# A change to a kernel

A Trainium2 kernel in raw Bass. Each change is traced through the code before it is run; then its result is given, and at the end why.

## The inputs

From the reference program:

~~~python
kernel_name = 'mk_lm_tower_d1_tok_ids512_r4_5c5a82'
~~~

The reference program's inputs, by name, type and shape:

~~~text
x: int32 [16, 512]
L0_tok_W: float32 [128, 50257]
L0_attn_W1: float32 [128, 10]
L0_attn_W2: float32 [10, 128]
L0_ffn_router_w1: float32 [128, 128]
L0_ffn_router_b1: float32 [128]
L0_ffn_router_w2: float32 [8, 128]
L0_ffn_router_b2: float32 [8]
L0_ffn_norm_s_w: float32 [128]
L0_ffn_norm_s_b: float32 [128]
L0_ffn_norm_t_w: float32 [128]
L0_ffn_norm_t_b: float32 [128]
L0_ffn_sp_in_w: float32 [4, 384, 128]
L0_ffn_sp_in_b: float32 [4, 384]
L0_ffn_sp_out_w: float32 [4, 128, 128]
L0_ffn_sp_out_b: float32 [4, 128]
L0_ffn_tq_w: float32 [4, 128, 128]
L0_ffn_tq_b: float32 [4, 128]
L0_ffn_tk_w: float32 [4, 128, 128]
L0_ffn_tk_b: float32 [4, 128]
L0_ffn_tv_w: float32 [4, 128, 128]
L0_ffn_tv_b: float32 [4, 128]
L0_ffn_tp_w: float32 [4, 128, 128]
L0_ffn_tp_b: float32 [4, 128]
L0_ffn_cross_in_w: float32 [384, 128]
L0_ffn_cross_in_b: float32 [384]
L0_ffn_cross_out_w: float32 [128, 128]
L0_ffn_cross_out_b: float32 [128]
L0_ffn_norm_mlp_w: float32 [128]
L0_ffn_norm_mlp_b: float32 [128]
L0_ffn_mlp_w1: float32 [512, 128]
L0_ffn_mlp_b1: float32 [512]
L0_ffn_mlp_w2: float32 [128, 512]
L0_ffn_mlp_b2: float32 [128]
~~~

## The kernel

This version passes the check below. Parts that the changes do not touch are left out, as marked.

~~~python
from contextlib import ExitStack
import concourse.bass as bass
from concourse import mybir
ALU = mybir.AluOpType
ACT = mybir.ActivationFunctionType
AX_X = mybir.AxisListType.X
F32 = mybir.dt.float32
BF16 = mybir.dt.bfloat16
I32 = mybir.dt.int32
U32 = mybir.dt.uint32
P = 128
B, T = 16, 512
NB = T // P
H, HD = 8, 16
K = 4
F = 4 * P
NPART = 3
Q_PARTS = (0, 0, 0, 1, 1, 2)
K_PARTS = (0, 1, 2, 0, 1, 0)
NPROD = len(Q_PARTS)
RA = NPROD * HD
RB = RA + NPART
GQ = H // 4
EPS = 1e-5
SCALE = HD ** -0.5
SCALE_D = 512.0 ** -0.5
# ... lines 27 to 29 left out
TILES = H * NB
# ... lines 31 to 40 left out
def exists(b):
    return not isinstance(b, int) or 0 <= b < B
def desk_count(i):
    n = 3
    for j in range(i):
        n += sum(exists(j + DESK_BATCH[u]) for s in DESK for u in s)
# ... lines 47 to 49 left out
def desk_use(name, b):
    if name[0] in "qkv" and name[1] == "S" and isinstance(b, int) and b == 0:
# ... lines 52 to 54 left out
    at = order.index(name)
    if isinstance(i, int):
        return desk_count(i) + sum(exists(i + DESK_BATCH[u]) for u in order[:at])
    return DESK_FIRST + DESK_USES * (i - STEADY[0]) + at
def unit_no(kind, b):
    if kind == "C":
        return 3 * B - 1 if isinstance(b, int) and b == B - 1 else 3 * b + 4
    if isinstance(b, int) and b == 0:
        return "ST".index(kind)
    return 3 * b - 1 + "ST".index(kind)
def ring_place(kind, b, n, ring):
    steady = {"S": -1, "T": 0, "C": 4}
    u = unit_no(kind, b) if isinstance(b, int) else steady[kind] % 3
    assert 3 * TILES % ring == 0
    return (TILES * u + n) % ring
def at_least(eng, sem, value):
    if not isinstance(value, int) or value > 0:
        eng.wait_ge(sem, value)
def program(nc, x_ids, table, w12, router_w1, router_b1, router_w2, router_b2, norms, s_in, s_out, t_in, t_out,
            c_in, c_out, c_bias, mlp_w1, mlp_b1, mlp_w2, mlp_b2, out):
    out_v = out.rearrange("b (n p) d -> b p n d", p=P)
    with ExitStack() as ctx:
        ident = ctx.enter_context(nc.sbuf_tensor("ident", [P, P], F32))
        low = ctx.enter_context(nc.sbuf_tensor("low", [P, 1], F32))
        high = ctx.enter_context(nc.sbuf_tensor("high", [P, 1], F32))
        eps_t = ctx.enter_context(nc.sbuf_tensor("eps_t", [P, NB], F32))
        minus_half = ctx.enter_context(nc.sbuf_tensor("minus_half", [P, NB], F32))
        norm_cols = ctx.enter_context(nc.sbuf_tensor("norm_cols", [P, 6], F32))
        expert = ctx.enter_context(nc.sbuf_tensor("expert", [1, 2 * B], I32))
        X = ctx.enter_context(nc.sbuf_tensor("X", [P, B * NB, P + 2], F32))
        xhatT = ctx.enter_context(nc.sbuf_tensor("xhatT", [P, B, T], F32))
        psum = ctx.enter_context(nc.psum_tensor("psum", [P, 8, 512], F32))
        scrap = ctx.enter_context(nc.sbuf_tensor("scrap", [1, 1], F32))
        shared = (scrap, ident, low, high, eps_t, minus_half, norm_cols, expert, X, xhatT, psum)
# ... lines 89 to 91 left out
def settle(nc, scrap):
    nc.vector.memset(scrap[:], 0.0)
def tokens(tile, b, n):
    return tile[:, bass.ds(NB * b + n, 1), 0:P].rearrange("p o d -> p (o d)")
def embed_and_mix(nc, shared, x_ids, table, w12, router_w1, router_b1, router_w2, router_b2, norms, out_v):
    scrap, ident, low, high, eps_t, minus_half, norm_cols, expert, X, xhatT, psum = shared
    with ExitStack() as ctx:
        def sb(name, shape, dt=F32):
            return ctx.enter_context(nc.sbuf_tensor(name, shape, dt))
        def sem(name):
            return ctx.enter_context(nc.semaphore(name))
        ids = sb("ids", [P, B * NB], I32)
        w12_t = sb("w12_t", [P, 64])
        rw1 = sb("rw1", [P, P])
        rb1 = sb("rb1", [P, 1])
        rw2 = sb("rw2", [P, 2 * K])
        rb2 = sb("rb2", [B, 2 * K])
        place = sb("place", [B, K])
        mean_col = sb("mean_col", [P, 1])
# ... lines 111 to 130 stand in the diff
        rl = sb("rl", [B, 2 * K])
        rsc = sb("rsc", [B, 8])
        rex = sb("rex", [B, 2 * K])
# ... lines 134 to 157 stand in the diff
        recip = sem("recip")
        h2_ready = sem("h2_ready")
        h2_saved = sem("h2_saved")
        six2, stats2, var2, rstd2 = sem("six2"), sem("stats2"), sem("var2"), sem("rstd2")
        x_ready = sem("x_ready")
        x_stored = sem("x_stored")
        six3, stats3, var3, rstd3 = sem("six3"), sem("stats3"), sem("var3"), sem("rstd3")
        xh_ready = sem("xh_ready")
        turned2 = sem("turned2")
        xhatT_kept = sem("xhatT_kept")
# ... lines 168 to 175 stand in the diff
                sp.dma_start(ids[:], x_ids).then_inc(loaded, 16)
                sp.dma_start(w12_t[:], w12).then_inc(loaded, 16)
                sp.dma_start(rw1[:], router_w1).then_inc(loaded, 16)
                sp.dma_start(rb1[:], router_b1).then_inc(loaded, 16)
# ... lines 180 to 194 stand in the diff
                                 h[:, bass.ds(NB * b, NB), :]).then_inc(h2_saved, 16)
                sp.wait_ge(r_dve, 10)
                sp.dma_start(expert[:], rid_i[:]).then_inc(expert_in, 16)
                sp.wait_ge(h2_saved, 16 * B)
                sp.wait_ge(expert_in, 16)
            @block.gpsimd
            def _(pool):
                nc.gpsimd.memset(ident[:], 0.0)
                nc.gpsimd.memset(mean_col[:], 1.0 / T)
                nc.gpsimd.memset(eps_t[:], EPS)
                nc.gpsimd.memset(minus_half[:], -0.5)
                nc.gpsimd.iota(place[:], pattern=[[1, K]], base=-K, channel_multiplier=0,
                               allow_small_or_imprecise_dtypes=True).then_inc(consts, 1)
                pool.wait_ge(consts, 1)
                nc.gpsimd.affine_select(out=ident[:], in_=ident[:], compare_op=ALU.not_equal, fill=1.0, base=0,
                                        pattern=[[-1, P]], channel_multiplier=1).then_inc(consts, 1)
                pool.wait_ge(loaded, 16 * LOADS)
                def fetch(b):
                    if b >= 2:
                        pool.wait_ge(got[b % 2], 64 * (b // 2))
                    for n in range(NB):
                        nc.gpsimd.indirect_dma_start(
# ... lines 217 to 238 stand in the diff
                    dve.wait_ge(six_ready, b + 1)
                    settle(nc, scrap)
# ... lines 241 to 249 stand in the diff
                nc.vector.memset(ksd[RA:RA + 32, :, :], 1.0)
                dve.wait_ge(consts, 2)
                nc.vector.tensor_reduce(high[:], ident[:].rearrange("p (j r) -> p j r", r=32)[:, :, HD:32],
# ... lines 253 to 323 stand in the diff
                nc.vector.tensor_tensor(rl[:], psum[0:B, 1, 0:2 * K], rb2[:], ALU.add).then_inc(r_dve, 1)
                dve.wait_ge(r_dve, 2)
                nc.vector.tensor_reduce(rsc[:, 0:1], rl[:], AX_X, ALU.max).then_inc(r_dve, 1)
                dve.wait_ge(r_dve, 3)
                nc.vector.tensor_scalar(rsc[:, 1:2], rsc[:, 0:1], -1.0, None, ALU.mult).then_inc(r_dve, 1)
                dve.wait_ge(r_act, 2)
                nc.vector.reciprocal(rsc[:, 3:4], rsc[:, 2:3]).then_inc(r_dve, 1)
                dve.wait_ge(r_dve, 5)
                nc.vector.tensor_scalar(rl[:], rex[:], rsc[:, 3:4], None, ALU.mult).then_inc(r_dve, 1)
                dve.wait_ge(r_dve, 6)
                nc.vector.tensor_reduce(rsc[:, 4:6], rl[:].rearrange("b (a k) -> b a k", a=2), AX_X, ALU.max)\
                    .then_inc(r_dve, 1)
                dve.wait_ge(r_dve, 7)
                for a in range(2):
                    last = nc.vector.scalar_tensor_tensor(out=rpen[:, K * a:K * a + K], in0=rl[:, K * a:K * a + K],
                                                          scalar=rsc[:, 4 + a:5 + a], in1=place[:],
                                                          op0=ALU.is_ge, op1=ALU.mult)
                last.then_inc(r_dve, 1)
                dve.wait_ge(r_dve, 8)
                nc.vector.tensor_reduce(rid[:], rpen[:].rearrange("b (a k) -> b a k", a=2), AX_X, ALU.min)\
                    .then_inc(r_dve, 1)
                dve.wait_ge(r_dve, 9)
# ... lines 346 to 385 stand in the diff
                nc.scalar.activation(rex[:], rl[:], ACT.Exp, bias=rsc[:, 1:2], accum_out=rsc[:, 2:3]).then_inc(r_act, 1)
            @block.tensor
# ... lines 388 to 442 stand in the diff
                    at_least(pe, xhatT_kept, b)
# ... lines 444 to 454 stand in the diff
                pe.wait_ge(r_act, 1)
                nc.tensor.matmul(psum[0:B, 1, 0:2 * K], rh[:], rw2[:], start=True, stop=True).then_inc(r_pe, 1)
def attend(nc, shared, s_in, s_out, t_in, t_out, c_in, c_out, c_bias):
    scrap, ident, low, high, eps_t, minus_half, norm_cols, expert, X, xhatT, psum = shared
    with ExitStack() as ctx:
        def sb(name, shape, dt=F32):
            return ctx.enter_context(nc.sbuf_tensor(name, shape, dt))
        def sem(name):
            return ctx.enter_context(nc.semaphore(name))
        KINDS = "STC"
# ... lines 465 to 473 left out
        mx = {k: sb(f"mx_{k}", [P, TILES]) for k in KINDS}
# ... lines 475 to 481 left out
        rem = [sb(f"rem_{c}", [P, T]) for c in "qk"]
        parts = [sb(f"parts_{c}", [P, NPART, T], BF16) for c in "qk"]
        ng = sb("ng2", [TILES, P])
        ng_r = sb("ng2_r", [TILES, P])
        ng_p = sb("ng2_p", [TILES, NPART, P], BF16)
        probs = sb("probs2", [P, 2, 4, T])
# ... lines 488 to 508 left out
        rows_in = {k: sem(f"rows_in_{k}") for k in KINDS}
        scored = sem("scored2")
        reduced = sem("reduced2")
        neg_step = sem("neg_step2")
        logits_in = sem("logits_in2")
        exped = sem("exped2")
        summed = sem("summed2")
# ... lines 516 to 519 left out
        recip = sem("recip2")
        o_ready = sem("o_ready")
        x_biased = sem("x_biased")
        LOGITS, SUMS, DESK_BANK = RL, RL + RC, RL + RC + 1
        desk = psum[:, DESK_BANK, :]
        sums = psum[:, SUMS, :]
        def affine_no(i, slot):
            if isinstance(i, int) and i == B:
                return 3 * (B - 1) + 2
            return 3 * i + 1 + slot if not isinstance(i, int) or i else 1 + slot
        def input_no(name, b):
            if name == "xres":
                return affine_no(b + 1, 0)
            if isinstance(b, int) and b == 0:
# ... lines 534 to 539 left out
        def before(kind, b):
            if kind == "T":
                return "S", b
            if kind == "C":
                return ("C", b - 1) if isinstance(b, int) and b == B - 1 else ("T", b + 1)
            if isinstance(b, int) and b < 2:
# ... lines 546 to 548 left out
            return P * (tile // 4 % NB) if kind == "T" else 0
        def whole_loop(eng, slot_program):
# ... lines 551 to 554 left out
            with eng.Fori(STEADY[0], STEADY[1]) as i:
# ... lines 556 to 561 left out
        with nc.Block() as block:
            @block.sync
            def _(sp):
                for tile, source in ((w_in["C"], c_in), (w_out["C"], c_out), (ob, c_bias)):
                    sp.dma_start(tile[:], source).then_inc(w_fixed, 16)
                def weights(kind, b, tile, packs, done, use):
# ... lines 568 to 572 left out
                    sp.dma_start(tile[:], packs[bass.ds(e, 1), :, :].rearrange("o p n -> p (o n)")).then_inc(done, 16)
                def stack(kind, b):
                    if exists(b):
                        if not isinstance(b, int) or b >= 1:
                            sp.wait_ge(logits_in, TILES * (unit_no(kind, b - 1) + 1))
                        for c, (tile, order) in enumerate(((qs[kind], Q_PARTS), (ks[kind], K_PARTS))):
                            sp.wait_ge(lo_done, 2 * unit_no(kind, b) + c + 1)
                            sp.wait_ge(mid_done, 2 * unit_no(kind, b) + c + 1)
                            for g in range(NPROD):
                                sp.dma_start(tile[HD * g:HD * g + HD, :, :],
                                             parts[c][:, order[g], :]).then_inc(stack_in[kind], 16)
                def slot_program(i, slot):
                    (kn, bn), _, (kb, bb), _ = units(i, slot)
                    if exists(bb):
                        sp.wait_ge(neg_step, 5 * (unit_no(kb, bb) + 1))
                        for k in range(NPART):
                            sp.dma_start(qs[kb][RA + k:RA + k + 1, :, :].rearrange("o h (n t) -> o (h n) t", t=P),
                                         ng_p[:, k, :]).then_inc(rows_in[kb], 16)
# ... lines 591 to 602 left out
            def _(pool):
# ... lines 604 to 613 left out
                def affine(to, b, norm, name):
                    number = input_no(name, b)
                    at_least(pool, affine_done, number)
                    w, s = (norm_cols[:, c:c + 1].broadcast_to([P, T]) for c in (2 * norm, 2 * norm + 1))
                    nc.gpsimd.tensor_tensor(scaled[:], xhatT[:, bass.ds(b, 1), :].rearrange("p o t -> p (o t)"), w,
                                            ALU.mult).then_inc(scaled_in, 1)
                    pool.wait_ge(scaled_in, number + 1)
                    nc.gpsimd.tensor_tensor(to[:], scaled[:], s, ALU.add).then_inc(affine_done, 1)
# ... lines 622 to 633 left out
                def slot_program(i, slot):
# ... lines 635 to 644 left out
                    if exists(bo):
                        u = unit_no(ko, bo)
                        pool.wait_ge(recip, u + 1)
                        at_least(pool, desk_full, (desk_use("o" + before(ko, bo)[0], before(ko, bo)[1]) + 1)
                                 if before(ko, bo) else 0)
                        nc.gpsimd.tensor_tensor(oT[:], u_all[:], s_recip[:], ALU.mult).then_inc(o_ready, 1)
# ... lines 651 to 662 left out
            def _(dve):
                for k in KINDS:
                    nc.vector.memset(ks[k][RA:P, :, :], 1.0)
                nc.vector.tensor_copy(ident_bf[:], ident[:]).then_inc(consts, 1)
                dve.wait_ge(ones_in, 1)
                def reduce(kind, b, n):
                    u = unit_no(kind, b)
                    dve.wait_ge(scored, TILES * u + n + 1)
                    last_key = P * (n % NB + 1) if kind == "T" else T
                    nc.vector.tensor_reduce(mx[kind][:, n:n + 1], psum[:, ring_place(kind, b, n, RL), 0:last_key], AX_X, ALU.max)\
                        .then_inc(reduced, 1)
                def negate(kind, b):
                    u = unit_no(kind, b)
                    dve.wait_ge(desk_full, desk_use("m" + kind, b) + 1)
                    nc.vector.tensor_scalar(ng[:], desk[0:TILES, 0:P], -1.0, None, ALU.mult).then_inc(desk_free, 1)
                    dve.wait_ge(desk_free, desk_use("m" + kind, b) + 1)
                    if before(kind, b):
                        pk, pb = before(kind, b)
                        dve.wait_ge(rows_in[pk], 16 * NPART * (pb + 1))
                    nc.vector.tensor_copy(ng_p[:, 0, :], ng[:]).then_inc(neg_step, 1)
                    dve.wait_ge(neg_step, 5 * u + 1)
                    nc.vector.tensor_tensor(ng_r[:], ng[:], ng_p[:, 0, :], ALU.subtract).then_inc(neg_step, 1)
                    dve.wait_ge(neg_step, 5 * u + 2)
                    nc.vector.tensor_copy(ng_p[:, 1, :], ng_r[:]).then_inc(neg_step, 1)
                    dve.wait_ge(neg_step, 5 * u + 3)
                    nc.vector.tensor_tensor(ng_p[:, 2, :], ng_r[:], ng_p[:, 1, :], ALU.subtract).then_inc(neg_step, 2)
# ... lines 689 to 717 left out
                def slot_program(i, slot):
                    (kn, bn), (ka, ba), (kb, bb), (ko, bo) = units(i, slot)
                    for n in range(TILES):
# ... lines 721 to 726 left out
                        if exists(bo):
                            if n == 12:
                                merge(ko, bo)
                            if n == 26 and ko == "T":
                                at = desk_use("oT", bo)
# ... lines 732 to 735 left out
                                nc.vector.scalar_tensor_tensor(out=t_outT[:], in0=desk, scalar=w_out["T"][:, O_B:O_B + 1],
                                                               in1=xres[:], op0=ALU.add, op1=ALU.add)\
# ... lines 738 to 747 left out
            def _(act):
# ... lines 749 to 766 left out
                def exponential(kind, b, n):
# ... lines 768 to 772 left out
                    nc.scalar.activation(probs[:, n // 4 % 2, n % 4, t0:T], psum[:, LOGITS + ring_place(kind, b, n, RC), t0:T], ACT.Exp,
                                         scale=SCALE).then_inc(exped, 1)
                def reciprocal(kind, b):
                    u = unit_no(kind, b)
                    act.wait_ge(swapped, u + 1)
                    nc.scalar.activation(s_log[:], s_right[:], ACT.Ln).then_inc(logged, 1)
                    act.wait_ge(logged, u + 1)
                    at_least(act, o_ready, u)
                    nc.scalar.activation(s_recip[:], s_log[:], ACT.Exp, scale=-1.0).then_inc(recip, 1)
# ... lines 782 to 819 left out
            def _(pe):
# ... lines 821 to 823 left out
                def project(kind, b, c):
                    if not exists(b):
                        return
                    source = {"S": xn, "T": xt, "C": t_outT if c else s_outT}[kind]
# ... lines 828 to 856 left out
                def logits(kind, b, n):
                    u = unit_no(kind, b)
                    if n == 0:
                        pe.wait_ge(rows_in[kind], 16 * NPART * (b + 1))
                    at_least(pe, exped, TILES * u + n - RC + 1)
                    hd, s, t0 = n // 16 * 4 + n % 4, n // 4 % NB, first_key(kind, n)
                    bank = LOGITS + ring_place(kind, b, n, RC)
                    last = nc.tensor.matmul(psum[:, bank, t0:T], ks[kind][0:RB, hd, P * s:P * s + P],
                                            qs[kind][0:RB, hd, t0:T], start=True, stop=True)
                    if kind == "T":
                        last = nc.tensor.matmul(psum[:, bank, t0:t0 + P], ident_bf[:], mask_col[:],
                                                start=False, stop=True, skip_group_check=True)
                    last.then_inc(logits_in, 1)
# ... lines 870 to 924 left out
def feed_forward(nc, shared, mlp_w1, mlp_b1, mlp_w2, mlp_b2, out_v):
    scrap, ident, low, high, eps_t, minus_half, norm_cols, expert, X, xhatT, psum = shared
    with ExitStack() as ctx:
        def sb(name, shape, dt=F32):
            return ctx.enter_context(nc.sbuf_tensor(name, shape, dt))
        def sem(name):
            return ctx.enter_context(nc.semaphore(name))
# ... lines 932 to 935 left out
        six = sb("six3", [P, NB, 6])
        mv = sb("mv3", [P, NB, 2])
        vare = sb("vare3", [P, NB])
        rstd = sb("rstd3_t", [P, NB])
        xs = sb("xs3", [P, NB, P])
# ... lines 941 to 947 left out
        six_r, stats, var, root = sem("six_r"), sem("stats_r"), sem("var_r"), sem("root_r")
# ... lines 949 to 953 left out
        TURN, DOWN = 0, 5
        with nc.Block() as block:
            @block.sync
            def _(sp):
                for tile, source in ((w1, mlp_w1), (b1, mlp_b1), (w2, mlp_w2), (b2, mlp_b2)):
                    sp.dma_start(tile[:], source).then_inc(loaded, 16)
                def fetch(b, odd):
                    sp.dma_start(h2[:, odd, :, :], out_v[bass.ds(b, 1), :, :, :].rearrange("b p n d -> p (b n) d"))\
                        .then_inc(h2_in[odd], 16)
# ... lines 963 to 999 left out
            def _(dve):
                def normalise(b):
                    for n in range(NB):
                        last = nc.vector.bn_stats(six[:, n, :], tokens(X, b, n))
                    last.then_inc(six_r, 1)
                    dve.wait_ge(six_r, b + 1)
                    settle(nc, scrap)
                    for n in range(NB):
                        last = nc.vector.bn_aggr(mv[:, n, :], six[:, n, :])
                    last.then_inc(stats, 1)
                    dve.wait_ge(stats, b + 1)
                    dve.wait_ge(root, b + 1)
                    at_least(dve, turned, b)
                    for n in range(NB):
                        last = nc.vector.tensor_scalar(xs[:, n, :], tokens(X, b, n), mv[:, n, 0:1], rstd[:, n:n + 1],
                                                       ALU.subtract, ALU.mult)
                    last.then_inc(normed, 1)
# ... lines 1017 to 1053 left out
            def _(pe):
                pe.wait_ge(loaded, 64)
                def turn(b):
                    pe.wait_ge(normed, b + 1)
                    at_least(pe, hT_ready, b)
                    for n in range(NB):
                        last = nc.tensor.transpose(psum[:, TURN, P * n:P * n + P], xs[:, n, :], ident[:])
                    last.then_inc(turned, 1)
# ... lines 1062 to 1134 left out
~~~

## The check

Each version is built for the chip and then run in the instruction-level simulator with its race detector on. The run must end, and the outputs must be finite and agree with the reference within bounds. A version can fail by a data race, a semaphore race, a deadlock, NaN or inf, wrong values, a read of memory that it has not written, or a refusal by the build. The simulator fills memory that was never written with NaN and refuses most reads of bytes that still belong to an earlier tile.

## Change 1, to the kernel above

~~~diff
--- before.py
+++ after.py
@@ -111,20 +111,24 @@
         h = sb("h", [P, B * NB, P])
         six = sb("six", [P, NB, 6])
         mv = sb("mv", [P, NB, 2])
+        std = sb("std", [P, NB])
+        rstd = sb("rstd", [P, NB])
+        mv2 = sb("mv2", [P, 2, NB, 2])
+        rstd2_t = sb("rstd2_t", [P, 2, NB])
+        mv3 = sb("mv3_t", [P, NB, 2])
+        rstd3_t = sb("rstd3_1", [P, NB])
         vare = sb("vare", [P, NB])
-        rstd = sb("rstd", [P, NB])
-        xs = sb("xs", [P, NB, P])
+        xs = sb("xs", [P, 2, NB, P])
         xh = sb("xh", [P, NB, P])
         xT = sb("xT", [P, T])
-        lr_r = sb("lr_r", [64, T])
         parts = sb("parts", [64, NPART, B, T], BF16)
         qsd = sb("qsd", [P, B, T], BF16)
         ksd = sb("ksd", [P, B, T], BF16)
         mx = sb("mx", [P, B * NB])
-        ng = sb("ng", [B * NB, P])
-        ng_r = sb("ng_r", [B * NB, P])
-        ng_p = sb("ng_p", [B * NB, NPART, P], BF16)
-        probs = sb("probs", [P, NB, T])
+        ng = sb("ng", [B * NB // 2, 2, P])
+        ng_r = sb("ng_r", [B * NB // 2, 2, P])
+        ng_p = sb("ng_p", [B * NB // 2, 2, NPART, P], BF16)
+        probs = sb("probs", [P, 2, NB, T])
         rsum = sb("rsum", [P, NB])
         pooled = sb("pooled", [P, B])
         rh = sb("rh", [P, B])
@@ -134,24 +138,23 @@
         rpen = sb("rpen", [B, 2 * K])
         rid = sb("rid", [B, 2])
         rid_i = sb("rid_i", [B, 2], I32)
-        lr = xhatT[0:64, :, :]
+        rem = xhatT[0:64, :, :]
         loaded = sem("loaded")
         consts = sem("consts")
         halves = sem("halves")
         got = [sem("got0"), sem("got1")]
-        six1, stats1, var1, rstd1 = sem("six1"), sem("stats1"), sem("var1"), sem("rstd1")
+        six1, stats1, std1, rstd1 = sem("six1"), sem("stats1"), sem("std1"), sem("rstd1")
         normed1 = sem("normed1")
-        x_kept = sem("x_kept")
         turned1 = sem("turned1")
         xT_ready = sem("xT_ready")
         lr_ready = sem("lr_ready")
-        lr_f32, lr_hi, lr_rem, lr_mid, lr_lo = (sem(n) for n in ("lr_f32", "lr_hi", "lr_rem", "lr_mid", "lr_lo"))
+        lr_hi, lr_rem, lr_mid, lr_lo = (sem(n) for n in ("lr_hi", "lr_rem", "lr_mid", "lr_lo"))
         stacked = sem("stacked")
         scored = sem("scored")
         reduced = sem("reduced")
         max_turned = sem("max_turned")
         neg_step = sem("neg_step")
-        rows_in = sem("rows_in")
+        rows_in = [sem("rows_in0"), sem("rows_in1")]
         logits_in = sem("logits_in")
         exped = sem("exped")
         summed = sem("summed")
@@ -168,8 +171,19 @@
         pooled_in = sem("pooled_in")
         r_pe, r_act, r_dve = sem("r_pe"), sem("r_act"), sem("r_dve")
         expert_in = sem("expert_in")
-        TURN, LR, POOLED = 6, 5, 7
+        MAXIMA, LR, TURN, POOLED = 4, 5, 6, 7
         LOADS = 7
+        LO_LAG, SCORE_LAG, MAX_LAG = 4, 5, 6
+        def halves_of_pairs(eng, body, peeled, steady, last):
+            for pair in range(peeled):
+                body(2 * pair, 0)
+                body(2 * pair + 1, 1)
+            with eng.Fori(peeled, steady) as pair:
+                body(2 * pair, 0)
+                body(2 * pair + 1, 1)
+            for pair in range(steady, last):
+                body(2 * pair, 0)
+                body(2 * pair + 1, 1)
         with nc.Block() as block:
             @block.sync
             def _(sp):
@@ -180,15 +194,24 @@
                 sp.dma_start(rw2[:], router_w2).then_inc(loaded, 16)
                 sp.dma_start(rb2[:], router_b2).then_inc(loaded, 16)
                 sp.dma_start(norm_cols[:], norms).then_inc(loaded, 16)
-                sp.wait_ge(lr_lo, B)
-                for g in range(NPROD):
-                    sp.dma_start(qsd[HD * g:HD * g + HD, :, :], parts[0:HD, Q_PARTS[g], :, :]).then_inc(stacked, 16)
-                    sp.dma_start(ksd[HD * g:HD * g + HD, :, :],
-                                 parts[32:32 + HD, K_PARTS[g], :, :]).then_inc(stacked, 16)
-                sp.wait_ge(neg_step, 5)
-                for k in range(NPART):
-                    sp.dma_start(qsd[RA + k:RA + k + 1, :, :].rearrange("o b (n t) -> o (b n) t", t=P),
-                                 ng_p[:, k, :]).then_inc(rows_in, 16)
+                def stack(pair):
+                    sp.wait_ge(lr_lo, 2 * pair + 2)
+                    at_least(sp, stacked, 16 * 2 * NPROD * pair)
+                    both = bass.ds(2 * pair, 2)
+                    for g in range(NPROD):
+                        sp.dma_start(qsd[HD * g:HD * g + HD, both, :], parts[0:HD, Q_PARTS[g], both, :])\
+                            .then_inc(stacked, 16)
+                        sp.dma_start(ksd[HD * g:HD * g + HD, both, :], parts[32:32 + HD, K_PARTS[g], both, :])\
+                            .then_inc(stacked, 16)
+                stack(0)
+                with sp.Fori(1, B // 2) as pair:
+                    stack(pair)
+                for half in range(2):
+                    sp.wait_ge(neg_step, 5 * half + 5)
+                    for k in range(NPART):
+                        sp.dma_start(qsd[RA + k:RA + k + 1, B // 2 * half:B // 2 * half + B // 2, :]
+                                     .rearrange("o b (n t) -> o (b n) t", t=P), ng_p[:, half, k, :])\
+                            .then_inc(rows_in[half], 16)
                 with sp.Fori(0, B) as b:
                     sp.wait_ge(h2_ready, b + 1)
                     sp.dma_start(out_v[bass.ds(b, 1), :, :, :].rearrange("b p n d -> p (b n) d"),
@@ -217,22 +240,29 @@
                             h[:, NB * b + n, :], None, table,
                             bass.IndirectOffsetOnAxis(ap=ids[:, NB * b + n:NB * b + n + 1].bitcast(U32), axis=0),
                         ).then_inc(got[b % 2], 16)
-                def root(b, stats, var, done):
-                    pool.wait_ge(stats, b + 1)
+                def low_part(b):
+                    pool.wait_ge(lr_mid, b + 1)
+                    nc.gpsimd.tensor_tensor(parts[:, 2, b, :], rem[:, b, :], parts[:, 1, b, :], ALU.subtract)\
+                        .then_inc(lr_lo, 1)
+                for b in range(B + LO_LAG):
+                    if exists(b):
+                        fetch(b)
+                    if exists(b - LO_LAG):
+                        low_part(b - LO_LAG)
+                def root(stats, var, done, number, mv, rstd):
+                    pool.wait_ge(stats, number + 1)
                     nc.gpsimd.tensor_tensor(vare[:], mv[:, :, 1], eps_t[:], ALU.add).then_inc(var, 1)
-                    pool.wait_ge(var, b + 1)
-                    nc.gpsimd.tensor_tensor(rstd[:], vare[:], minus_half[:], ALU.pow).then_inc(done, 1)
-                for b in range(B + 1):
-                    if b < B:
-                        fetch(b)
-                    if b >= 1:
-                        root(b - 1, stats1, var1, rstd1)
-                with pool.Fori(0, B) as b:
-                    root(b, stats2, var2, rstd2)
-                    root(b, stats3, var3, rstd3)
+                    pool.wait_ge(var, number + 1)
+                    nc.gpsimd.tensor_tensor(rstd, vare[:], minus_half[:], ALU.pow).then_inc(done, 1)
+                def roots(b, odd):
+                    if exists(b):
+                        root(stats2, var2, rstd2, b, mv2[:, odd, :, :], rstd2_t[:, odd, :])
+                    if exists(b - 1):
+                        root(stats3, var3, rstd3, b - 1, mv3[:], rstd3_t[:])
+                halves_of_pairs(pool, roots, 1, B // 2, B // 2 + 1)
             @block.vector
             def _(dve):
-                def statistics(source, b, six_ready, stats):
+                def statistics(source, b, six_ready, stats, mv):
                     for n in range(NB):
                         last = nc.vector.bn_stats(six[:, n, :], source(n))
                     last.then_inc(six_ready, 1)
@@ -241,9 +271,9 @@
                     for n in range(NB):
                         last = nc.vector.bn_aggr(mv[:, n, :], six[:, n, :])
                     last.then_inc(stats, 1)
-                def normalise(to, source, done):
-                    for n in range(NB):
-                        last = nc.vector.tensor_scalar(to[:, n, :], source(n), mv[:, n, 0:1], rstd[:, n:n + 1],
+                def normalise(to, source, mv, rstd, done):
+                    for n in range(NB):
+                        last = nc.vector.tensor_scalar(to(n), source(n), mv[:, n, 0:1], rstd[:, n:n + 1],
                                                        ALU.subtract, ALU.mult)
                     last.then_inc(done, 1)
                 nc.vector.memset(X[:, :, P:P + 1], 1.0)
@@ -253,71 +283,73 @@
                                         mybir.AxisListType.XY, ALU.add).then_inc(halves, 1)
                 dve.wait_ge(halves, 1)
                 nc.vector.tensor_scalar(low[:], high[:], -1.0, 1.0, ALU.mult, ALU.add)
-                def first_norm(pair):
-                    for odd in range(2):
-                        b = 2 * pair + odd
-                        dve.wait_ge(got[odd], 64 * pair + 64)
+                def first_norm(b, odd):
+                    if exists(b):
+                        dve.wait_ge(got[odd], 64 * (b // 2 if isinstance(b, int) else (b - odd) // 2) + 64)
                         settle(nc, scrap)
-                        statistics(lambda n: tokens(h, b, n), b, six1, stats1)
+                        statistics(lambda n: tokens(h, b, n), b, six1, stats1, mv)
+                    if exists(b - MAX_LAG):
+                        dve.wait_ge(scored, b - MAX_LAG + 1)
+                        nc.vector.tensor_reduce(mx[:, bass.ds(NB * (b - MAX_LAG), NB)], psum[:, 0:4, :], AX_X, ALU.max)\
+                            .then_inc(reduced, 1)
+                    if exists(b):
+                        dve.wait_ge(std1, b + 1)
+                        nc.vector.reciprocal(rstd[:], std[:]).then_inc(rstd1, 1)
+                        dve.wait_ge(stats1, b + 1)
                         dve.wait_ge(rstd1, b + 1)
-                        dve.wait_ge(stats1, b + 1)
-                        at_least(dve, turned1, b)
-                        normalise(xs, lambda n: tokens(h, b, n), normed1)
-                        dve.wait_ge(normed1, b + 1)
-                        nc.vector.tensor_copy(X[:, bass.ds(NB * b, NB), 0:P], xs[:]).then_inc(x_kept, 1)
-                first_norm(0)
-                with dve.Fori(1, B // 2) as pair:
-                    first_norm(pair)
-                with dve.Fori(0, B) as b:
-                    dve.wait_ge(lr_hi, b + 1)
-                    at = lr[:, bass.ds(b, 1), :]
-                    nc.vector.tensor_tensor(at, at, parts[:, 0, bass.ds(b, 1), :], ALU.subtract).then_inc(lr_rem, 1)
-                with dve.Fori(0, B) as b:
-                    dve.wait_ge(lr_mid, b + 1)
-                    nc.vector.tensor_tensor(parts[:, 2, bass.ds(b, 1), :], lr[:, bass.ds(b, 1), :],
-                                            parts[:, 1, bass.ds(b, 1), :], ALU.subtract).then_inc(lr_lo, 1)
-                with dve.Fori(0, B) as b:
-                    dve.wait_ge(scored, b + 1)
-                    nc.vector.tensor_reduce(mx[:, bass.ds(NB * b, NB)], psum[:, 0:4, :], AX_X, ALU.max)\
-                        .then_inc(reduced, 1)
-                dve.wait_ge(max_turned, 1)
-                nc.vector.tensor_scalar(ng[:], psum[0:B * NB, 4, 0:P], -1.0, None, ALU.mult).then_inc(neg_step, 1)
-                dve.wait_ge(neg_step, 1)
-                nc.vector.tensor_copy(ng_p[:, 0, :], ng[:]).then_inc(neg_step, 1)
-                dve.wait_ge(neg_step, 2)
-                nc.vector.tensor_tensor(ng_r[:], ng[:], ng_p[:, 0, :], ALU.subtract).then_inc(neg_step, 1)
-                dve.wait_ge(neg_step, 3)
-                nc.vector.tensor_copy(ng_p[:, 1, :], ng_r[:]).then_inc(neg_step, 1)
-                dve.wait_ge(neg_step, 4)
-                nc.vector.tensor_tensor(ng_p[:, 2, :], ng_r[:], ng_p[:, 1, :], ALU.subtract).then_inc(neg_step, 1)
-                def second_norms(b):
-                    dve.wait_ge(summed, b + 1)
-                    sums = psum[:, 4:6, :].rearrange("p a (c e) -> p a c e", c=2)
-                    nc.vector.reciprocal(rsum[:].rearrange("p (a c) -> p a c", a=2), sums[:, :, :, P]).then_inc(recip, 1)
-                    dve.wait_ge(recip, b + 1)
-                    for n in range(NB):
-                        last = nc.vector.scalar_tensor_tensor(
-                            out=tokens(h, b, n), in0=sums[:, n // 2, n % 2, 0:P], scalar=rsum[:, n:n + 1],
-                            in1=tokens(h, b, n), op0=ALU.mult, op1=ALU.add)
-                    last.then_inc(h2_ready, 1)
-                    dve.wait_ge(h2_ready, b + 1)
-                    settle(nc, scrap)
-                    statistics(lambda n: tokens(h, b, n), b, six2, stats2)
-                    dve.wait_ge(rstd2, b + 1)
-                    dve.wait_ge(stats2, b + 1)
-                    at_least(dve, pooled_in, b)
-                    at_least(dve, x_stored, b)
-                    normalise(xs, lambda n: tokens(h, b, n), x_ready)
-                    dve.wait_ge(x_ready, b + 1)
-                    settle(nc, scrap)
-                    statistics(lambda n: xs[:, n, :], b, six3, stats3)
-                    dve.wait_ge(rstd3, b + 1)
-                    dve.wait_ge(stats3, b + 1)
-                    at_least(dve, turned2, b)
-                    normalise(xh, lambda n: xs[:, n, :], xh_ready)
-                second_norms(0)
-                with dve.Fori(1, B) as b:
-                    second_norms(b)
+                        normalise(lambda n: tokens(X, b, n), lambda n: tokens(h, b, n), mv, rstd, normed1)
+                    if exists(b - 1):
+                        dve.wait_ge(lr_hi, b)
+                        nc.vector.tensor_tensor(rem[:, bass.ds(b - 1, 1), :].rearrange("p o t -> p (o t)"),
+                                                psum[0:64, LR, :],
+                                                parts[:, 0, bass.ds(b - 1, 1), :].rearrange("p o t -> p (o t)"),
+                                                ALU.subtract).then_inc(lr_rem, 1)
+                halves_of_pairs(dve, first_norm, MAX_LAG // 2, B // 2, (B + MAX_LAG) // 2)
+                def negate(half):
+                    dve.wait_ge(max_turned, half + 1)
+                    nc.vector.tensor_scalar(ng[:, half, :], psum[0:B * NB // 2, MAXIMA, 0:P], -1.0, None, ALU.mult)\
+                        .then_inc(neg_step, 1)
+                    dve.wait_ge(neg_step, 5 * half + 1)
+                    nc.vector.tensor_copy(ng_p[:, half, 0, :], ng[:, half, :]).then_inc(neg_step, 1)
+                    dve.wait_ge(neg_step, 5 * half + 2)
+                    nc.vector.tensor_tensor(ng_r[:, half, :], ng[:, half, :], ng_p[:, half, 0, :], ALU.subtract)\
+                        .then_inc(neg_step, 1)
+                    dve.wait_ge(neg_step, 5 * half + 3)
+                    nc.vector.tensor_copy(ng_p[:, half, 1, :], ng_r[:, half, :]).then_inc(neg_step, 1)
+                    dve.wait_ge(neg_step, 5 * half + 4)
+                    nc.vector.tensor_tensor(ng_p[:, half, 2, :], ng_r[:, half, :], ng_p[:, half, 1, :], ALU.subtract)\
+                        .then_inc(neg_step, 1)
+                negate(0)
+                negate(1)
+                def second_norms(b, odd):
+                    if exists(b):
+                        dve.wait_ge(summed, b + 1)
+                        sums = psum[:, 4:6, :].rearrange("p a (c e) -> p a c e", c=2)
+                        nc.vector.reciprocal(rsum[:].rearrange("p (a c) -> p a c", a=2), sums[:, :, :, P])\
+                            .then_inc(recip, 1)
+                        dve.wait_ge(recip, b + 1)
+                        for n in range(NB):
+                            last = nc.vector.scalar_tensor_tensor(
+                                out=tokens(h, b, n), in0=sums[:, n // 2, n % 2, 0:P], scalar=rsum[:, n:n + 1],
+                                in1=tokens(h, b, n), op0=ALU.mult, op1=ALU.add)
+                        last.then_inc(h2_ready, 1)
+                        dve.wait_ge(h2_ready, b + 1)
+                        settle(nc, scrap)
+                        statistics(lambda n: tokens(h, b, n), b, six2, stats2, mv2[:, odd, :, :])
+                    if exists(b - 2):
+                        dve.wait_ge(rstd3, b - 1)
+                        at_least(dve, turned2, b - 2)
+                        normalise(lambda n: xh[:, n, :], lambda n: xs[:, odd, n, :], mv3, rstd3_t, xh_ready)
+                    if exists(b - 1):
+                        dve.wait_ge(rstd2, b)
+                        at_least(dve, pooled_in, b - 2)
+                        at_least(dve, x_stored, b - 2)
+                        normalise(lambda n: xs[:, 1 - odd, n, :], lambda n: tokens(h, b - 1, n),
+                                  mv2[:, 1 - odd, :, :], rstd2_t[:, 1 - odd, :], x_ready)
+                        dve.wait_ge(x_ready, b)
+                        settle(nc, scrap)
+                        statistics(lambda n: xs[:, 1 - odd, n, :], b - 1, six3, stats3, mv3)
+                halves_of_pairs(dve, second_norms, 1, B // 2, B // 2 + 1)
                 dve.wait_ge(pooled_in, B)
                 nc.vector.tensor_copy(pooled[:], psum[:, POOLED, 0:B]).then_inc(r_dve, 1)
                 dve.wait_ge(r_pe, 2)
@@ -346,40 +378,41 @@
                 nc.vector.tensor_scalar(rid_i[:], rid[:], float(K), float(K - 1), ALU.add, ALU.min).then_inc(r_dve, 1)
             @block.scalar
             def _(act):
-                def factors(b):
-                    act.wait_ge(turned1, b + 1)
-                    at_least(act, lr_ready, b)
-                    nc.scalar.activation(xT[:], psum[:, TURN, :], ACT.Copy).then_inc(xT_ready, 1)
-                    act.wait_ge(lr_ready, b + 1)
-                    nc.scalar.activation(lr[:, bass.ds(b, 1), :].rearrange("p o t -> p (o t)"), psum[0:64, LR, :],
-                                         ACT.Copy).then_inc(lr_f32, 1)
-                factors(0)
-                with act.Fori(1, B) as b:
-                    factors(b)
-                with act.Fori(0, B) as b:
-                    act.wait_ge(lr_f32, b + 1)
-                    nc.scalar.activation(parts[:, 0, bass.ds(b, 1), :], lr[:, bass.ds(b, 1), :], ACT.Copy)\
-                        .then_inc(lr_hi, 1)
-                with act.Fori(0, B) as b:
-                    act.wait_ge(lr_rem, b + 1)
-                    nc.scalar.activation(parts[:, 1, bass.ds(b, 1), :], lr[:, bass.ds(b, 1), :], ACT.Copy)\
-                        .then_inc(lr_mid, 1)
-                def soften(b):
+                def factors(b, odd):
+                    if exists(b):
+                        act.wait_ge(stats1, b + 1)
+                        at_least(act, rstd1, b)
+                        nc.scalar.activation(std[:], mv[:, :, 1], ACT.Sqrt, bias=eps_t[:, 0:1]).then_inc(std1, 1)
+                        act.wait_ge(turned1, b + 1)
+                        at_least(act, lr_ready, b)
+                        nc.scalar.activation(xT[:], psum[:, TURN, :], ACT.Copy).then_inc(xT_ready, 1)
+                    if exists(b - 1):
+                        act.wait_ge(lr_rem, b)
+                        nc.scalar.activation(parts[:, 1, bass.ds(b - 1, 1), :], rem[:, bass.ds(b - 1, 1), :], ACT.Copy)\
+                            .then_inc(lr_mid, 1)
+                    if exists(b):
+                        act.wait_ge(lr_ready, b + 1)
+                        nc.scalar.activation(parts[:, 0, bass.ds(b, 1), :].rearrange("p o t -> p (o t)"),
+                                             psum[0:64, LR, :], ACT.Copy).then_inc(lr_hi, 1)
+                halves_of_pairs(act, factors, 1, B // 2, B // 2 + 1)
+                def soften(b, odd):
                     act.wait_ge(logits_in, b + 1)
-                    at_least(act, summed, b)
-                    nc.scalar.activation(probs[:], psum[:, 0:4, :], ACT.Exp, scale=SCALE_D).then_inc(exped, 1)
-                def keep(b):
+                    at_least(act, summed, b - 1)
+                    nc.scalar.activation(probs[:, odd, :, :], psum[:, 0:4, :], ACT.Exp, scale=SCALE_D).then_inc(exped, 1)
+                def keep(b, odd):
                     act.wait_ge(x_ready, b + 1)
                     act.wait_ge(summed, b + 1)
-                    nc.scalar.activation(X[:, bass.ds(NB * b, NB), 0:P], xs[:], ACT.Copy).then_inc(x_stored, 1)
+                    nc.scalar.activation(X[:, bass.ds(NB * b, NB), 0:P], xs[:, odd, :, :], ACT.Copy).then_inc(x_stored, 1)
                     act.wait_ge(turned2, b + 1)
                     nc.scalar.activation(xhatT[:, bass.ds(b, 1), :].rearrange("p o t -> p (o t)"),
                                          psum[:, TURN, :], ACT.Copy).then_inc(xhatT_kept, 1)
-                soften(0)
-                with act.Fori(1, B) as b:
-                    soften(b)
-                    keep(b - 1)
-                keep(B - 1)
+                def soften_and_keep(b, odd):
+                    if exists(b + 1):
+                        soften(b + 1, 1 - odd)
+                    if exists(b - 2):
+                        keep(b - 2, odd)
+                soften(0, 0)
+                halves_of_pairs(act, soften_and_keep, 1, B // 2 - 1, B // 2 + 1)
                 act.wait_ge(r_pe, 1)
                 nc.scalar.activation(rh[:], psum[:, 0, 0:B], ACT.Gelu, bias=rb1[:]).then_inc(r_act, 1)
                 act.wait_ge(r_dve, 4)
@@ -388,55 +421,56 @@
             def _(pe):
                 pe.wait_ge(consts, 2)
                 pe.wait_ge(loaded, 16 * LOADS)
-                def factors(b):
-                    pe.wait_ge(normed1, b + 1)
-                    at_least(pe, xT_ready, b)
-                    for n in range(NB):
-                        last = nc.tensor.transpose(psum[:, TURN, P * n:P * n + P], xs[:, n, :], ident[:])
-                    last.then_inc(turned1, 1)
-                    pe.wait_ge(xT_ready, b + 1)
-                    at_least(pe, lr_f32, b)
-                    nc.tensor.matmul(psum[0:64, LR, :], w12_t[:], xT[:], start=True, stop=True).then_inc(lr_ready, 1)
-                factors(0)
-                with pe.Fori(1, B) as b:
-                    factors(b)
-                pe.wait_ge(stacked, 16 * 2 * NPROD)
-                def scores(b):
-                    at_least(pe, reduced, b)
-                    for n in range(NB):
-                        last = nc.tensor.matmul(
-                            psum[:, n, :], qsd[0:RA, bass.ds(b, 1), P * n:P * n + P].rearrange("p o t -> p (o t)"),
-                            ksd[0:RA, bass.ds(b, 1), :].rearrange("p o t -> p (o t)"), start=True, stop=True)
-                    last.then_inc(scored, 1)
-                scores(0)
-                with pe.Fori(1, B) as b:
-                    scores(b)
-                pe.wait_ge(reduced, B)
-                nc.tensor.transpose(psum[0:B * NB, 4, 0:P], mx[:], ident[:]).then_inc(max_turned, 1)
-                pe.wait_ge(rows_in, 16 * NPART)
-                pe.wait_ge(neg_step, 1)
-                pe.wait_ge(x_kept, B)
-                def mix(b):
+                def factors(b, odd):
+                    if exists(b):
+                        pe.wait_ge(normed1, b + 1)
+                        at_least(pe, xT_ready, b)
+                        for n in range(NB):
+                            last = nc.tensor.transpose(psum[:, TURN, P * n:P * n + P], tokens(X, b, n), ident[:])
+                        last.then_inc(turned1, 1)
+                    if exists(b - SCORE_LAG):
+                        c = b - SCORE_LAG
+                        pair = (c // 2 if isinstance(c, int) else (c - (1 - odd)) // 2)
+                        pe.wait_ge(stacked, 16 * 2 * NPROD * (pair + 1))
+                        at_least(pe, reduced, c)
+                        for n in range(NB):
+                            last = nc.tensor.matmul(
+                                psum[:, n, :], qsd[0:RA, bass.ds(c, 1), P * n:P * n + P].rearrange("p o t -> p (o t)"),
+                                ksd[0:RA, bass.ds(c, 1), :].rearrange("p o t -> p (o t)"), start=True, stop=True)
+                        last.then_inc(scored, 1)
+                    if exists(b):
+                        pe.wait_ge(xT_ready, b + 1)
+                        at_least(pe, lr_rem, b)
+                        nc.tensor.matmul(psum[0:64, LR, :], w12_t[:], xT[:], start=True, stop=True).then_inc(lr_ready, 1)
+                halves_of_pairs(pe, factors, (SCORE_LAG + 1) // 2, B // 2, (B + SCORE_LAG + 1) // 2)
+                for half in range(2):
+                    pe.wait_ge(reduced, B // 2 * half + B // 2)
+                    at_least(pe, neg_step, 5 * half)
+                    nc.tensor.transpose(psum[0:B * NB // 2, MAXIMA, 0:P],
+                                        mx[:, B * NB // 2 * half:B * NB // 2 * (half + 1)], ident[:])\
+                        .then_inc(max_turned, 1)
+                def logits(b):
                     at_least(pe, exped, b)
                     for n in range(NB):
                         last = nc.tensor.matmul(
                             psum[:, n, :], ksd[0:RB, bass.ds(b, 1), P * n:P * n + P].rearrange("p o t -> p (o t)"),
                             qsd[0:RB, bass.ds(b, 1), :].rearrange("p o t -> p (o t)"), start=True, stop=True)
                     last.then_inc(logits_in, 1)
+                def mix(b, odd):
                     pe.wait_ge(exped, b + 1)
                     at_least(pe, h2_ready, b)
                     for n in range(NB):
                         for s in range(NB):
                             last = nc.tensor.matmul(
                                 psum[:, 4 + n // 2, 256 * (n % 2):256 * (n % 2) + P + 1],
-                                probs[:, s, P * n:P * n + P],
+                                probs[:, odd, s, P * n:P * n + P],
                                 X[:, bass.ds(NB * b + s, 1), 0:P + 1].rearrange("p o d -> p (o d)"),
                                 start=(s == 0), stop=(s == NB - 1))
                     last.then_inc(summed, 1)
-                def turn(b):
+                def turn(b, odd):
                     pe.wait_ge(x_ready, b + 1)
                     for n in range(NB):
-                        last = nc.tensor.matmul(psum[:, POOLED, bass.ds(b, 1)], xs[:, n, :], mean_col[:],
+                        last = nc.tensor.matmul(psum[:, POOLED, bass.ds(b, 1)], xs[:, odd, n, :], mean_col[:],
                                                 start=(n == 0), stop=(n == NB - 1))
                     last.then_inc(pooled_in, 1)
                     pe.wait_ge(xh_ready, b + 1)
@@ -444,11 +478,18 @@
                     for n in range(NB):
                         last = nc.tensor.transpose(psum[:, TURN, P * n:P * n + P], xh[:, n, :], ident[:])
                     last.then_inc(turned2, 1)
-                mix(0)
-                with pe.Fori(1, B) as b:
-                    mix(b)
-                    turn(b - 1)
-                turn(B - 1)
+                def mix_and_turn(b, odd):
+                    if exists(b + 1):
+                        logits(b + 1)
+                    if exists(b):
+                        mix(b, odd)
+                    if exists(b - 2):
+                        turn(b - 2, odd)
+                for half in range(2):
+                    pe.wait_ge(rows_in[half], 16 * NPART)
+                pe.wait_ge(neg_step, 6)
+                logits(0)
+                halves_of_pairs(pe, mix_and_turn, 1, B // 2 - 1, B // 2 + 1)
                 pe.wait_ge(r_dve, 1)
                 pe.wait_ge(exped, B)
                 nc.tensor.matmul(psum[:, 0, 0:B], rw1[:], pooled[:], start=True, stop=True).then_inc(r_pe, 1)
~~~

### Trace

1. Hunks in order.
- Buffers: adds `std`, `mv2`, `rstd2_t`, `mv3`, `rstd3_t`; doubles `xs` and `probs`; splits `ng`, `ng_r`, `ng_p` by half; drops `lr_r`.
- Names and semaphores: `rem` replaces `lr` over `xhatT[0:64]`; `std1` replaces `var1`; `x_kept` and `lr_f32` go; `rows_in` becomes a pair; MAXIMA is bank 4; adds `halves_of_pairs`.
- SP: stacks per pair, row DMAs per half.
- Pool: `low_part`, then `roots` over two statistics streams.
- DVE: first norm, maxima and remainder in one lagged loop; `negate` per half; second norms lagged.
- ACT: `factors` with Sqrt; `soften` and `keep` lagged.
- PE: scores inside `factors`, two maxima transposes, logits one batch ahead, `turn` two behind.

2. Space, bytes per partition, small tensors rounded to 32. Shared: X 33280, xhatT 32768, the rest 832, giving 66880. Loaded inputs and constants: 1184. h and its statistics: 33152. xs 4096, xh 2048, xT 2048. parts 49152, qsd 16384, ksd 16384. mx 256, ng 1024, ng_r 1024, ng_p 1536. probs 16384. Router parts 352. The total is 211904. The Trainium skill gives about 208 KiB usable, or 212992. It fits by about 1,000 bytes.

3. Do the loop bounds cover every batch? DVE `first_norm` runs pairs 0–2 unrolled, 3–7 in the loop, 8–10 after, so b is 0..21. The reduce of `b - 6` runs for 0..15, and the remainder of `b - 1` last runs at b=16. PE has c = b-5: c=0 at b=5, c=15 at b=20. For symbolic even b, c is odd and `(c - (1 - odd)) // 2` is (c-1)/2; for odd b, c is even and gives c/2. Both are right. ACT reaches b=17, so `mid(15)` runs at 16. Every count reaches 16.

4. Can the first pipeline deadlock? PE at b=5 waits `stacked` 192, so SP needs `lr_lo` 2. Pool gives that in its trip 5, after `fetch(5)`, from `lr_mid` 2. ACT gives `lr_mid` 2 in trip 2 from `lr_rem` 2, which DVE gives in trip 2. Middle trip: PE b=13, c=8 needs low_part(9), so ACT and DVE trip 10; DVE there waits `scored` 5, given by PE trip 9. Last even c=14 at PE trip 19 needs `lr_rem` 16 from DVE trip 16, which waits `scored` 11 from PE trip 15. Each wait points backwards.

5. Bank 5 in phase one. PE writes LR(b) after `lr_rem` b; ACT reads it on `lr_ready` b+1; DVE reads it on `lr_hi`. So the three take turns. Banks 0–3 are rewritten after `reduced` c. TURN is guarded by `xT_ready`, and xT by ACT's wait on `lr_ready` b. The remainder has one PSUM input and one SBUF input, which is legal.

6. Statistics in phase one. DVE rewrites mv(b) after having waited `std1` b, so ACT's Sqrt has read the old values. ACT rewrites `std` after `rstd1` b. Does `eps_t[:, 0:1]` as bias come after its memset? ACT waits `stats1`, and DVE waited `consts` 2 before its first statistics. X is written straight by `normalise`; PE waits `normed1`, which also covers the removed `x_kept` before `mix`.

7. Stacking: `lr_lo` follows `lr_mid`, `lr_rem` and `lr_hi`, so all three parts are complete. SP waits `stacked` 192·pair before issuing the next twelve, so no increments of two pairs mix at a PE threshold. rem lies in `xhatT`; `keep` overwrites it only after logits, hence after every `lr_lo` and stack.

8. Maxima: half 0 transposes mx columns 0..31 to bank 4 after `reduced` 8; half 1 waits `reduced` 16 and `neg_step` 5. Row order (b n) matches the destination `qsd[..., 8·half:8·half+8, :]` viewed as 32 rows of 128. PE then waits `neg_step` 6, reached by the second half's read of bank 4, before `mix` reuses it. Each `rows_in` is waited at its full 48.

9. Slots in phase two. `soften(b+1, 1-odd)` fills probs of its parity and waits `summed` b, so the batch two earlier has been mixed. `logits(b+1)` waits `exped` b+1, so banks 0–3 are free. At DVE trip b, x(b-1) goes into `xs[:, 1 - odd]` over x(b-3): `pooled_in` and `x_stored` b-2 both cover b-3, and DVE's own reader was in trip b-1. `turn(b-2, odd)` and `keep(b-2, odd)` read parity b. xh is rewritten after `turned2` b-2.

10. Deadlock in phase two? DVE trip b waits `summed` b+1; PE `mix(b)` comes before `turn(b-2)`, which itself needs `xh_ready` b-1 from DVE trip b. `x_stored` b-2 comes from ACT trip b-1 after `soften(b)`, whose logits PE issued in trip b-1. Pool trip b gives rstd2(b), then rstd3(b-1) from DVE trip b. DVE last runs 16 and 17: xh(14), x(15), xh(15). No cycle appears.

11. Removed `stats2` and `stats3` waits: `rstd2` b and `rstd3` b-1 come from Pool after those statistics, so DVE's read of mv2 or mv3 stays ordered. mv3 is rewritten after Pool's read, proved by `rstd3` b-1; `rstd3_t` after `stats3` b, which follows `normalise` of b-2. `six` is rewritten only after a later DVE instruction has been waited on.

12. Is `vare` safe? In `roots(b)`, pow of stream 2 reads `vare[:]`; the next add waits `stats3` b, which does not depend on that pow. So a write follows a read on the same engine with no semaphore. The Trainium skill says a Q7 core takes its share of N+1 after finishing its share of N, and its stale case is a read of another core's partitions. Both instructions use the same partition split, so core order covers this write after read. The detector's rule for this is not printed, which leaves some risk.

13. Forecast: a pass. No unordered cross-engine access, missing write, or cycle emerged. The riskiest new access is `vare` being reused by interleaved roots, closed by per-core program order on Pool; next is `xs` over two slots, closed by `at_least(dve, pooled_in, b - 2)` and `at_least(dve, x_stored, b - 2)`. If it fails, a reported race on `vare` is likeliest.

Verdict before the run: it passes the check (chance of passing: 66 in 100).

### Result

The version was refused by the build.

~~~text
AssertionError: a register-held lhsT / LDWEIGHTS address is not supported with float32 operands
  line 420, in embed_and_mix: @block.tensor
  line 445, in _: halves_of_pairs(pe, factors, (SCORE_LAG + 1) // 2, B // 2, (B + SCORE_LAG + 1) // 2)
  line 182, in halves_of_pairs: body(2 * pair, 0)
  line 429, in factors: last = nc.tensor.transpose(psum[:, TURN, P * n:P * n + P], tokens(X, b, n), ident[:])
~~~

## Trying a fix

The build refuses a float32 stationary operand whose address is held in a register. In `nc.tensor.transpose(psum[:, TURN, ...], tokens(X, b, n), ident[:])` the data is that operand, and `tokens` slices X with `bass.ds(NB * b + n, 1)`. The traceback enters through `body(2 * pair, 0)` at line 182, the `Fori` body, where b is a register value. The line was set off by writing `normalise` straight into X; before, PE turned `xs[:, n, :]`. A repair needs a fixed address in both trips of a pair: `xs[:, odd, n, :]`, idle in this phase. X then needs its copy again, and PE its wait. Elsewhere the printed float32 stationary operands are fixed (`w12_t`, `mx`, `probs[:, odd, ...]`, `xs[:, odd, ...]`, `xh`, `rw1`, `rh`, and `xs[:, n, :]` in `feed_forward`); `qsd` and `ksd` are BF16.

~~~diff
--- before.py
+++ after.py
@@ -146,4 +146,5 @@
         six1, stats1, std1, rstd1 = sem("six1"), sem("stats1"), sem("std1"), sem("rstd1")
         normed1 = sem("normed1")
+        x_kept = sem("x_kept")
         turned1 = sem("turned1")
         xT_ready = sem("xT_ready")
@@ -298,5 +299,8 @@
                         dve.wait_ge(stats1, b + 1)
                         dve.wait_ge(rstd1, b + 1)
-                        normalise(lambda n: tokens(X, b, n), lambda n: tokens(h, b, n), mv, rstd, normed1)
+                        at_least(dve, turned1, b - 1)
+                        normalise(lambda n: xs[:, odd, n, :], lambda n: tokens(h, b, n), mv, rstd, normed1)
+                        dve.wait_ge(normed1, b + 1)
+                        nc.vector.tensor_copy(X[:, bass.ds(NB * b, NB), 0:P], xs[:, odd, :, :]).then_inc(x_kept, 1)
                     if exists(b - 1):
                         dve.wait_ge(lr_hi, b)
@@ -427,5 +431,5 @@
                         at_least(pe, xT_ready, b)
                         for n in range(NB):
-                            last = nc.tensor.transpose(psum[:, TURN, P * n:P * n + P], tokens(X, b, n), ident[:])
+                            last = nc.tensor.transpose(psum[:, TURN, P * n:P * n + P], xs[:, odd, n, :], ident[:])
                         last.then_inc(turned1, 1)
                     if exists(b - SCORE_LAG):
@@ -489,4 +493,5 @@
                     pe.wait_ge(rows_in[half], 16 * NPART)
                 pe.wait_ge(neg_step, 6)
+                pe.wait_ge(x_kept, B)
                 logits(0)
                 halves_of_pairs(pe, mix_and_turn, 1, B // 2 - 1, B // 2 + 1)
~~~

The transpose now has one of two fixed addresses. Slot `odd` is rewritten after `turned1` reaches b - 1, which covers batch b - 2. ACT's `std1` for b already follows `turned1` b, so the wait adds no cycle. `x_kept` reaches 16 before PE's wait. No buffer grows, so the space total stays 211904. The refusal hid everything after it: the reuse of `vare` in the interleaved roots and the lagged slots remain the main risk. Chance of passing: 70 in 100.

The patched version failed with a data race.

~~~text
RaceCondition: Single-core race (core 0)
WRITE(vare) without proper synchronization with prior op READ(vare) which is Pool instruction #93, but this WRITE is only synchronized with Pool instructions through #92.
Prior Instruction I-467 :  PL TensorTensor wait:S[var2]>=1 out=[dt.float32@rstd2_t_set:[[8, 128], [1, 4]]] in=[dt.float32@vare_set:[[4, 128], [1, 4]], dt.float32@minus_half_set:[[4, 128], [1, 4]]] op=AluOpType.pow  update:S[rstd2]++1
Current Instruction I-469 :  PL TensorTensor wait:S[stats2]>=2 out=[dt.float32@vare_set:[[4, 128], [1, 4]]] in=[dt.float32@mv2_set+9:[[16, 128], [2, 4]], dt.float32@eps_t_set:[[4, 128], [1, 4]]] op=AluOpType.add  update:S[var2]++1
~~~

### A second try, on top of the first

The refusal is gone; a fault it hid shows. Step 12 of the trace named `vare` but held that core order covers it. The prior read, I-467 (Pool #93), is the `pow` of batch 0, which raises `rstd2`. The write, I-469, is the `add` of batch 1 behind `stats2` 2. Pool has waited on `var2` 1, the `add` before it, hence #92, and on nothing that shows #93 done. Before the change, DVE waited `rstd2` b + 1 before giving `stats3` b + 1, and `rstd3` b + 1 before the next `stats2`; the lag removed the second link, and the first no longer covers the `pow` that Pool issues just before stream 3's `add`. Stream 3's `add` has the same slip behind stream 2's `pow`. A repair gives each stream its own `vare` row and lets its `add` wait for that stream's previous `pow`: `done` at `number`. A shared row would need cross-stream waits that change at the ends, or an explicit drain.

~~~diff
--- before.py
+++ after.py
@@ -118,5 +118,5 @@
         mv3 = sb("mv3_t", [P, NB, 2])
         rstd3_t = sb("rstd3_1", [P, NB])
-        vare = sb("vare", [P, NB])
+        vare = sb("vare", [P, 2, NB])
         xs = sb("xs", [P, 2, NB, P])
         xh = sb("xh", [P, NB, P])
@@ -251,14 +251,15 @@
                     if exists(b - LO_LAG):
                         low_part(b - LO_LAG)
-                def root(stats, var, done, number, mv, rstd):
+                def root(stats, var, done, number, mv, rstd, vare):
                     pool.wait_ge(stats, number + 1)
-                    nc.gpsimd.tensor_tensor(vare[:], mv[:, :, 1], eps_t[:], ALU.add).then_inc(var, 1)
+                    at_least(pool, done, number)
+                    nc.gpsimd.tensor_tensor(vare, mv[:, :, 1], eps_t[:], ALU.add).then_inc(var, 1)
                     pool.wait_ge(var, number + 1)
-                    nc.gpsimd.tensor_tensor(rstd, vare[:], minus_half[:], ALU.pow).then_inc(done, 1)
+                    nc.gpsimd.tensor_tensor(rstd, vare, minus_half[:], ALU.pow).then_inc(done, 1)
                 def roots(b, odd):
                     if exists(b):
-                        root(stats2, var2, rstd2, b, mv2[:, odd, :, :], rstd2_t[:, odd, :])
+                        root(stats2, var2, rstd2, b, mv2[:, odd, :, :], rstd2_t[:, odd, :], vare[:, 0, :])
                     if exists(b - 1):
-                        root(stats3, var3, rstd3, b - 1, mv3[:], rstd3_t[:])
+                        root(stats3, var3, rstd3, b - 1, mv3[:], rstd3_t[:], vare[:, 1, :])
                 halves_of_pairs(pool, roots, 1, B // 2, B // 2 + 1)
             @block.vector
~~~

Before each `add`, Pool now sees the last reader of its own row finished; the other stream uses other bytes. The same wait orders successive writes of `rstd3_t`. Each wait is on an earlier Pool instruction, so no cycle arises. Two rows of 16 bytes fill the 32 that one took, so space stays the same. On DVE, waits on `recip`, `h2_ready` and `x_ready` cover the reuse of `six`, `mv3` and `xs`. What remains is a hidden fault later in the run. Chance of passing: 82 in 100.

The patched version passed the check.

The pass confirms that fixed-address `xs` slices cure the refusal and that the wait on `rstd2` cures the race reported on `vare`; the patched version was not run on a chip. It gives up writing X directly: DVE copies it again. The waits on `turned1` and `x_kept` add order that `std1` and `neg_step` 6 already imply. Separate `vare` rows were not tested without the waits, nor the waits alone.

## Why change 1 failed

The Trainium skill's tensor engine page gives a transpose as `out = in.T @ identity`, so the data takes the stationary place. The rule on its address is the build message's. Before the change `xs[:, n, :]` kept it static, and in `mix` X was only the moving operand beside static `probs`.

The second fault has its own rule, shown by the race report: the detector does not count Pool's program order as finishing an earlier read. A write after it needs a wait that shows the read done, directly or through another engine, or an explicit drain. The starting kernel had that through DVE, which waited for each root before giving the statistics for the next. The skill's GPSIMD page has each core finish its share of one instruction before it starts the next, and both instructions use the same partitions. So the report alone does not show wrong data on a chip.

On a chip. The build refuses this version, so no program exists and nothing reaches a chip.

The trace in hindsight. Step 6 missed the fault, though what it states is true. It noted "X is written straight by `normalise`; PE waits `normed1`" and treated the moved read as an ordering matter only. That the new operand was legal for a transpose was assumed, and no other step checked it.

The facts were printed: X is declared `F32`, `tokens` uses `bass.ds`, and the removed line had `xs[:, n, :]` with no batch index. Step 3 even separated the unrolled trips from the symbolic ones, yet used that only for the pair arithmetic.

Step 12 saw the same kind of gap on `vare`, between stream 2's `pow` and stream 3's `add`, with no semaphore between them, but closed it by core order. The reported pair is another one: stream 2's `pow` of batch 0 and its own `add` of batch 1, since `roots(0)` has no stream 3 part. The first try's run shows that the detector does not accept that. Step 12 had left this open, and step 13 ranked it as the likeliest failure; it was the second one, hidden by the build's refusal.

The pass forecast in step 13 is therefore false on two counts. The byte total in step 2 and the trip counts in steps 3 and 4 recount correctly.

To carry over. When a change gives a float32 transpose or matmul a new stationary operand or slice, check whether its address is held in a register, as a `Fori` index makes it. Trace one symbolic trip for operand legality as well as for order, since the peeled trips have static addresses. When a lag takes waits apart, look for each scratch buffer whose reuse those waits ordered, even on one engine.
